# A change to a kernel

A Trainium2 kernel in raw Bass. Each change is traced through the code before it is run; then its result is given, and at the end why.

## The inputs

From the reference program:

~~~python
kernel_name = 'mk_xattn_seq_d2_seqx_r4_b05c26'
~~~

The reference program's inputs, by name, type and shape:

~~~text
x: float32 [16, 512, 256]
ctx_1024: float32 [16, 1601, 256]
mask_BxSxS2_ik1: int32 [16, 512, 1601]
mask_1xS2_bf0: bool [1, 1601]
L0_xattn_Wq: float32 [256, 256]
L0_xattn_bq: float32 [256]
L0_xattn_Wk: float32 [256, 256]
L0_xattn_bk: float32 [256]
L0_xattn_Wv: float32 [256, 256]
L0_xattn_bv: float32 [256]
L0_xattn_Wo: float32 [256, 256]
L0_xattn_bo: float32 [256]
L0_xattn_ln_g: float32 [256]
L0_xattn_ln_b: float32 [256]
L1_xattn_m_norm_w: float32 [256]
L1_xattn_in_proj_w: float32 [256, 1288]
L1_xattn_conv_w: float32 [768, 4]
L1_xattn_conv_b: float32 [768]
L1_xattn_dt_bias: float32 [8]
L1_xattn_A_log: float32 [8]
L1_xattn_D_skip: float32 [8]
L1_xattn_gnorm_w: float32 [512]
L1_xattn_out_proj_w: float32 [512, 256]
L1_xattn_ca_ln_w: float32 [256]
L1_xattn_ca_ln_b: float32 [256]
L1_xattn_Wq: float32 [256, 256]
L1_xattn_Wk: float32 [256, 256]
L1_xattn_Wv: float32 [256, 256]
L1_xattn_Wo: float32 [256, 256]
~~~

## The kernel

This version passes the check below. Parts that the changes do not touch are left out, as marked.

~~~python
from contextlib import ExitStack
import concourse.bass as bass
from concourse import mybir
F32 = mybir.dt.float32
BF16 = mybir.dt.bfloat16
F32R = mybir.dt.float32r
I32 = mybir.dt.int32
U8 = mybir.dt.uint8
ALU = mybir.AluOpType
ACT = mybir.ActivationFunctionType
AX = mybir.AxisListType
P = 128
H0, HD0 = 16, 16
H1, HD1 = 8, 32
GH = 4
G0, G1 = H0 // GH, H1 // GH
# ... lines 17 to 19 left out
TAPS = 4
MASKED = -(2.0 ** 100)
PADDED = -(2.0 ** 120)
EPS = 1e-5
NPART = 3
# ... lines 25 to 33 left out
def xattn_mamba(nc, x, xt, ctxt, mask, maskt, mask1, wq0, bq0, wk0, bk0, wv0, bv0, wo0, bo0, ln_g, ln_b,
                norm_w, w_in, conv_w, conv_b, dt_bias, a_log, d_skip, gnorm_w, w_out, ca_w, ca_b,
                wq1, wk1, wv1, wo1, out):
    B, T, D = x.shape
    S = ctxt.shape[2]
    QT = T // P
    DT = D // P
# ... lines 41 to 46 left out
    CHUNKS = [(c, min(CW, SE - c)) for c in range(0, SE, CW)]
    KCH = [(c, min(CW, S - c)) for c in range(0, S, CW)]
    NC = len(CHUNKS)
# ... lines 50 to 52 left out
    RAW = GH * QT * NC
    NENT = G0 * (RAW + 1) + NC + 1
    NCOUNT = G0 * (RAW + 1)
# ... lines 56 to 62 stand in the diff
    DCONST = 16
    LEAD = 1
# ... lines 65 to 67 left out
    NROWS = GH + 1 + 3 + 2 * G1 + G0 - 1
    SPN = 7 + len(ATANH) + 2
    CORDER = [XT, XT + 1] + list(range(XT))
    with ExitStack() as ctx:
        def sb(name, shape, dt):
            return ctx.enter_context(nc.sbuf_tensor(name, shape, dt))
        def sem(name):
            return ctx.enter_context(nc.semaphore(name))
# ... lines 76 to 94 left out
        keep1_c = cols[:, 64:65]
        small = sb("small", [P, 4], F32)
        ident = sb("ident", [P, P], F32)
        identb = sb("identb", [P, P], BF16)
        upto = sb("upto", [P, P], F32)
        after = sb("after", [P, P], F32)
        ones = sb("ones", [P, P], F32)
        pick0 = sb("pick0", [P, 32], F32)
        pick1 = sb("pick1", [P, 32], F32)
        sel = sb("sel", [P, QT, P], F32)
        rsm = sb("rsm", [P, P], F32)
        neghalf = sb("neghalf", [P, 4], F32)
        ctxs = sb("ctxs", [P, DT, S], F32)
        xres = sb("xres", [P, QT, D], F32)
# ... lines 109 to 120 left out
        stats = sb("stats", [P, QT, 6], F32)
        moments = sb("moments", [P, QT, 2], F32)
        rstd = sb("rstd", [P, 3, QT], F32)
# ... lines 124 to 143 left out
        wq1_s = at("wq1_s", [P, DT, D], F32)
# ... lines 145 to 161 left out
        QS1 = [by_head(qst[:, 2 * g:2 * g + 2, :].rearrange("p a n -> p (a n)")) for g in range(G1)]
        base = place[0]
        PR = at("PR", [P, 2, GH, T], F32)
        q1hl = at_offset("q1hl", [P, DT, NPART1, T], F32R, base + GH * T * 4)
# ... lines 166 to 178 left out
        xs1 = zs[:, 0:2, :].rearrange("p a (b d) -> p (a b) d", d=D)
        xn = at("xn", [P, DT, T], F32)
# ... lines 181 to 207 left out
        ps = ctx.enter_context(nc.psum_tensor("ps", [P, 8, 512], F32))
# ... lines 209 to 218 left out
        s_proj = sem("s_proj")
# ... lines 220 to 226 left out
        s_slot = sem("s_slot")
        s_k1pad = sem("s_k1pad")
# ... lines 229 to 235 stand in the diff
        s_nm1 = sem("s_nm1")
        s_mrow1 = sem("s_mrow1")
        s_mload1 = [sem(f"s_mload1_{g}") for g in range(G1)]
        s_stack = [sem(f"s_stack{i}") for i in range(G0)]
        s_mload = [sem(f"s_mload{i}") for i in range(G0)]
# ... lines 241 to 305 left out
        s_h = sem("s_h")
        s_g = sem("s_g")
        s_g2 = sem("s_g2")
        s_op = sem("s_op")
        s_gr1 = sem("s_gr1")
        s_gr = sem("s_gr")
        s_blk = sem("s_blk")
        s_st1 = sem("s_st1")
        s_mom1 = sem("s_mom1")
        s_rstd1 = sem("s_rstd1")
        s_xs1 = sem("s_xs1")
        s_xst1 = sem("s_xst1")
        s_xn1 = sem("s_xn1")
        s_fin = sem("s_fin")
        s_out = sem("s_out")
        def alone(eng):
            eng.nop(nofuse=True)
        V_LN = (KT - 4) * 3 // 4 + 1
        V_IN = KT - 4 - V_LN
        PJ = []
        for layer in range(2):
            q = [(layer, "q", i) for i in range(DT)]
            k = [[(layer, "k", (i, c)) for c in range(NC)] for i in range(DT)]
            v = [(layer, "v", i) for i in range(KT)]
            if layer == 0:
                FRONT, BACK, V0 = q + k[0], k[1], v
# ... lines 332 to 338 stand in the diff
        NREST, NREST0 = len(rest_index), len(FRONT + BACK)
# ... lines 340 to 344 left out
        pj_bank = {}
        for n, item in enumerate(FRONT):
            pj_bank[item] = 6 + n % 2
        for item in V0:
# ... lines 349 to 356 stand in the diff
                ENTRIES.append(("raw", gi, k))
# ... lines 358 to 366 left out
        for kind, _, _ in ENTRIES:
# ... lines 368 to 389 left out
        ENTRIES1 = [("raw", 0, k) for k in range(UNITS)]
        ENTRIES1 += [("raw", 1, k) for k in range(4)] + [("turn", 0, 0)]
        ENTRIES1 += [("raw", 1, k) for k in range(4, UNITS)]
# ... lines 393 to 408 stand in the diff
            return 4 if gi == G0 - 1 and half == 1 and t % 2 == 1 else 2 * half
        PIECES = [(0, i, c, n) for i in range(QT) for c, n in KCH]
        PIECES += [(1, i, 0, T) for i in range(KT - 1)] + [(1, KT - 1, 0, T // 2), (1, KT - 1, T // 2, T // 2)]
# ... lines 412 to 414 left out
        def piece_dram(b, piece):
            kind, i, c, n = piece
            if kind == 0:
                return mask[b, i * P:(i + 1) * P, c:c + n], P, n
# ... lines 419 to 424 stand in the diff
            nload = 0
            for dst, src in (
# ... lines 427 to 432 left out
                (bv_s[:, :], bv0.unsqueeze(0).broadcast_to([P, D])),
                (bo_s[:, :], bo0.unsqueeze(0).broadcast_to([P, D])),
                (lng_s[:, :], ln_g.unsqueeze(0).broadcast_to([P, D])),
# ... lines 436 to 459 left out
            def load_pieces(b, bnext, lo, hi, first):
                for n in range(lo, hi):
                    src, rows, w = piece_dram(bnext, PIECES[n])
                    if not first or n >= 2:
                        sp.wait_ge(s_conv, n - 1 if first else (b + 1) * NPIECE + n - 1)
# ... lines 465 to 470 left out
            def stack(b, gi):
# ... lines 472 to 474 left out
                if gi == 0:
                    sp.dma_start(KS[0][KROWS:SROWS, :, :], krows.rearrange("r (h s) -> r h s", h=GH))\
                        .then_inc(s_stack[0], 16)
                for n, (kpart, qpart) in enumerate(TERMS):
                    sp.dma_start(KS[gi][HD0 * n:HD0 * (n + 1), :, 0:S], khl[p0:p0 + 64, kpart, 0:S])\
                        .then_inc(s_stack[gi], 16)
                for n, (kpart, qpart) in enumerate(TERMS):
                    sp.dma_start(QS[gi][HD0 * n:HD0 * (n + 1), :, :], qhl[p0:p0 + 64, blk, qpart, :])\
                        .then_inc(s_stack[gi], 16)
            def maxima_row(b, gi):
                sp.wait_ge(s_mrow, b * G0 + gi + 1)
                alone(sp)
                sp.dma_start(QS[gi][KROWS:SROWS, :, :], mrow[gi % 2][:, :]).then_inc(s_mload[gi], 16)
            def stack_k1(b, g, half):
                sp.wait_ge(s_restfree, rests(b, K1[NC * g + NC // 2 * (half + 1) - 1]) + 1)
                alone(sp)
                lo, hi = KHALF[half]
                for n, (kpart, qpart) in enumerate(TERMS1):
                    sp.dma_start(f(KS1[g][HD1 * n:HD1 * (n + 1), :, lo:hi]), f(khl1[:, kpart, lo:hi]))\
                        .then_inc(s_k1[g][half], 16)
            def rows_q1(b):
                sp.wait_ge(s_yp, LEAD + (b + 1) * QT)
# ... lines 497 to 509 stand in the diff
            sp.wait_ge(s_dconst, DCONST)
# ... lines 511 to 513 left out
            sp.dma_start(qrows1[0:NPART, :], vbuf[0:NPART, 0:GH * T]).then_inc(s_rows, 16)
            for h in range(2):
                sp.dma_start(qrows1[NPART:NPART + 1, h * GH * T // 2:(h + 1) * GH * T // 2], m1src[1:2, 0:GH * T // 2])\
                    .then_inc(s_rows, 16)
            sp.wait_ge(s_rows, 16 * (GH + 1 + 3))
            for g in range(G1):
# ... lines 520 to 522 left out
            sp.wait_ge(s_rows, 16 * (GH + 1 + 3 + 2 * G1))
# ... lines 524 to 533 left out
            with sp.Fori(0, B) as b:
                bn = (b + 1) % B
                sp.wait_ge(s_out, LEAD + b * 16 * QT)
                alone(sp)
                sp.dma_start(xres[:, :, :], x[b].rearrange("(i p) d -> p i d", p=P)).then_inc(s_x, 16)
# ... lines 539 to 548 left out
                for g in range(G1):
# ... lines 550 to 553 left out
                alone(sp)
                load_xt(bn)
                sp.wait_ge(s_vfree, (b + 1) * KT)
# ... lines 557 to 564 stand in the diff
                stack(b + 1, 0)
                load_pieces(b, bn, QT * NC, NPIECE, False)
                sp.wait_ge(s_pv, LEAD + b * NG * KT + G0 * KT + KT)
                alone(sp)
# ... lines 569 to 571 left out
                alone(sp)
                stack(b + 1, 2)
                for i in range(QT):
                    sp.wait_ge(s_fin, LEAD + b * QT + i + 1)
                    alone(sp)
                    sp.dma_start(out[b, i * P:(i + 1) * P, :], xres[:, i, :]).then_inc(s_out, 16)
            sp.wait_ge(s_out, LEAD + B * QT * 16)
            sp.wait_ge(s_ctx, (B + 1) * 16)
            sp.wait_ge(s_xt, (B + 1) * 16)
            sp.wait_ge(s_mload[0], LEAD + (B + 1) * 16)
            for gi in range(3):
                sp.wait_ge(s_stack[gi], LEAD + (B + 1) * STACK[gi])
        @block.gpsimd
        def _(pool):
            nc.gpsimd.memset(wo0_s[:, :, :], 0.0).then_inc(s_const, 1)
            nc.gpsimd.memset(ident[:, :], 0.0).then_inc(s_const, 1)
            nc.gpsimd.memset(ones[:, :], 1.0).then_inc(s_const, 1)
            nc.gpsimd.memset(pick0[:, :], 0.0).then_inc(s_const, 1)
            nc.gpsimd.memset(pick1[:, :], 0.0).then_inc(s_const, 1)
            nc.gpsimd.memset(sel[:, :, :], 0.0).then_inc(s_const, 1)
            nc.gpsimd.memset(neghalf[:, :], -0.5).then_inc(s_const, 1)
# ... lines 593 to 608 left out
            def convert(n, count):
                kind, i, c, w = PIECES[n]
# ... lines 611 to 661 left out
            with pool.Fori(0, B) as b:
# ... lines 663 to 667 left out
                for i in range(QT):
                    nc.gpsimd.tensor_tensor(xres[:, i, :], xres[:, i, :], bo_s[:, :], ALU.add).then_inc(s_xb, 1)
# ... lines 670 to 678 left out
                nc.gpsimd.tensor_scalar(rstd[:, 0, :], moments[:, :, 1], EPS, 1.0, ALU.add, ALU.mult).then_inc(s_ve, 1)
                pool.wait_ge(s_ve, b + 1)
                nc.gpsimd.tensor_tensor(rstd[:, 0, :], rstd[:, 0, :], neghalf[:, :], ALU.pow).then_inc(s_rstd, 1)
# ... lines 682 to 709 left out
                def scale_u(c):
                    n = b * QT + c + 1
                    pool.wait_ge(s_g2, n)
                    alone(pool)
                    nc.gpsimd.tensor_scalar(rstd[:, 2, c:c + 1], ssq[:, c:c + 1], 0.25 / DI, EPS, ALU.mult, ALU.add)\
                        .then_inc(s_gr1, 1)
                    pool.wait_ge(s_gr1, n)
                    nc.gpsimd.tensor_tensor(rstd[:, 2, c:c + 1], rstd[:, 2, c:c + 1], neghalf[:, c:c + 1], ALU.pow)\
                        .then_inc(s_gr, 1)
                for c in range(QT - 1):
# ... lines 720 to 728 left out
                    if c > 0:
                        pool.wait_ge(s_zi, b * (QT - 1) + c)
                        nc.gpsimd.tensor_tensor(
                            Hst[:, :].rearrange("p (h e) -> p h e", h=HM),
                            Hst[:, :].rearrange("p (h e) -> p h e", h=HM),
# ... lines 734 to 750 stand in the diff
                pool.wait_ge(s_vfix, 1 + 2 * (b + 1))
                def piece(n):
# ... lines 753 to 759 stand in the diff
                    piece(n)
                n = PIECE2
# ... lines 762 to 778 left out
        def _(pe):
# ... lines 780 to 782 left out
            def project(b, item, bank, before):
                layer, kind, i = item
# ... lines 785 to 808 left out
                mm.then_inc(s_proj, 1)
            def left(b, e):
# ... lines 811 to 816 left out
                elif ENTRIES[e][0] == "turn1":
                    pe.wait_ge(s_mrow1, b * G1)
                else:
                    pe.wait_ge(s_rawfree, LEAD + b * NCOUNT + counted[e] + 1)
            def entry(b, e):
                kind, gi, k = ENTRIES[e]
                bank = 4 + e % 2
                if kind == "raw" and k == 0:
                    pe.wait_ge(s_stack[gi], LEAD + (b + 1) * STACK[gi])
# ... lines 826 to 830 left out
                if kind == "turn1":
                    pe.wait_ge(s_nm1, b * G1)
                    pe.transpose(ps[0:NPART1 * 16, bank, 0:P], f(nm1[:, :]), ident[:, :]).then_inc(s_t1, 1)
# ... lines 834 to 839 left out
                h, i, c = k // (QT * NC), k // NC % QT, k % NC
                c0, w = CHUNKS[c]
                pe.matmul(ps[:, bank, 0:w], QS[gi][0:KROWS, h, i * P:(i + 1) * P], KS[gi][0:KROWS, h, c0:c0 + w],
                          start=True, stop=True).then_inc(s_raw, 1)
            def entry1(b, n):
                kind, g, k = ENTRIES1[n]
                bank = 2 * (n % NSETS)
                if kind == "raw" and k == 0:
# ... lines 848 to 854 stand in the diff
                    pe.wait_ge(s_nm1, b * G1 + g + 1)
# ... lines 856 to 862 stand in the diff
            def scores(b, gi, t, between):
# ... lines 864 to 889 left out
            def times_v(b, gi, t, between):
                if t == 0:
# ... lines 892 to 895 left out
                    if gi > G0:
                        pe.wait_ge(s_scopy, b * G1 + gi - G0)
# ... lines 898 to 918 left out
            def sums(b, gi):
# ... lines 920 to 925 left out
                else:
                    pe.wait_ge(s_scopy, b * G1 + gi - G0 + 1)
# ... lines 928 to 944 left out
            def group(b, gi):
# ... lines 946 to 952 left out
                if gi < G0:
                    pe.wait_ge(s_mload[gi], LEAD + (b + 1) * 16)
                    pe.wait_ge(s_stack[gi], LEAD + (b + 1) * STACK[gi])
                    pe.wait_ge(s_slot, b * G0 + gi + 1)
                else:
                    pe.wait_ge(s_mload1[gi - G0], LEAD + (b + 1) * 16 * NPART1)
# ... lines 959 to 991 left out
            for first in (s_pv, s_yp):
                pe.nop(nofuse=True).then_inc(first, LEAD)
            pe.wait_ge(s_xt, 16)
            pe.wait_ge(s_ctx, 16)
            for n, item in enumerate(FRONT):
                project(0, item, pj_bank[item], FRONT[n - 2] if n >= 2 else None)
            for e in ALONE0:
                entry(0, e)
            with pe.Fori(0, B) as b:
# ... lines 1001 to 1004 left out
                project_out(wo0_s, 0, G0 - 1, G0, range(1, 2))
# ... lines 1006 to 1017 stand in the diff
                        item = second.pop(0)
                        project(b, item, pj_bank[item], SECOND[k - 2] if k >= 2 else None)
# ... lines 1020 to 1032 left out
                pe.wait_ge(s_xn, DT * (b + 1))
                for j in range(1 + NCH + XT):
                    bank = (2 + j) % 4
# ... lines 1036 to 1068 left out
                for c in range(QT - 1):
                    cs = slice(c * P, (c + 1) * P)
                    mm = pe.transpose(ps[:, 7, cs], xc[:, NCH - 2, cs], ident[:, :])
                mm.then_inc(s_bt, 1)
                def x_tokens(c):
# ... lines 1074 to 1076 left out
                    else:
                        pe.wait_ge(s_dx, b * QT + c)
# ... lines 1079 to 1085 stand in the diff
                    else:
                        pe.wait_ge(s_ut, b * QT + c)
# ... lines 1088 to 1093 stand in the diff
                    elif c == 1:
                        pe.wait_ge(s_btok, b + 1)
                    elif c == 2:
                        pe.wait_ge(s_GM, b + 1)
                    for k in range(XT):
                        mm = pe.matmul(ps[:, OUT_BANK[c], 0:D], yt[:, k, c * P:(c + 1) * P], wout_s[:, k, :],
                                       start=(k == 0), stop=(k == XT - 1))
                    mm.then_inc(s_op, 1)
                x_tokens(0)
                for c in range(QT):
                    cs = slice(c * P, (c + 1) * P)
                    nb = b * QT + c
                    if c > 0:
                        pe.wait_ge(s_h, LEAD + b * (QT - 1) + c)
# ... lines 1108 to 1127 left out
                    if c < QT - 1:
# ... lines 1129 to 1133 left out
                        else:
                            pe.wait_ge(s_h, LEAD + b * (QT - 1) + c)
# ... lines 1136 to 1158 stand in the diff
                    item = front.pop(0)
                    if n == 0:
                        pe.wait_ge(s_xt, 16 * (b + 2))
# ... lines 1162 to 1174 stand in the diff
                pe.wait_ge(s_norm, LEAD + b * NG + NG - 1)
                pe.wait_ge(s_p, (b + 1) * NG * KT * 2)
# ... lines 1177 to 1179 left out
                project_out(wo1_s, 0, G1 - 1, G1, range(1), 4)
                spread(b, NG - 1)
                pe.wait_ge(s_ctxn, LEAD + b * NG + NG)
                project_out(wo1_s, 0, G1 - 1, G1, range(1, QT - 1), 4)
# ... lines 1184 to 1187 left out
        def _(act):
# ... lines 1189 to 1191 left out
            def take(b, item, bank):
                layer, kind, i = item
                n = rests(b, item)
                if kind == "q":
                    for slot in (2 * i, 2 * i + 1):
                        act.wait_ge(s_stack[slot], LEAD + b * STACK[slot])
                    dst, src, r, bias = qhl[:, i, 0, :], ps[:, bank, 0:T], rest[:, 0:T], bq_c[:, i:i + 1]
                else:
                    c, w = KCH[i[1]]
                    src, r = ps[:, bank, 0:w], rest[:, 0:w]
                    if layer == 0:
                        for slot in range(2):
                            if i[0] == 0:
                                act.wait_ge(s_stack[2 + slot], LEAD + b * STACK[2 + slot])
                            else:
                                act.wait_ge(s_stack[slot], LEAD + (b + 1) * STACK[slot])
                        if i[0] == 0:
                            for g in range(G1):
                                for half in range(2):
                                    act.wait_ge(s_k1[g][half], LEAD + b * STACK1)
                        dst, bias = khl[:, 0, c:c + w], bk_c[:, i[0]:i[0] + 1]
                    else:
                        if i[0] == 0:
                            for slot in range(2, G0):
                                act.wait_ge(s_stack[slot], LEAD + (b + 1) * STACK[slot])
                        else:
                            act.wait_ge(s_k1[0][i[1] // (NC // 2)], LEAD + (b + 1) * STACK1)
                        dst, bias = khl1[:, 0, c:c + w], 0.0
                act.wait_ge(s_proj, b * NPJ + pj_index[item] + 1)
                nc.scalar.activation(dst, src, ACT.Identity, bias=bias)
                if not isinstance(n, int) or n > 0:
                    act.wait_ge(s_restfree, n)
                nc.scalar.activation(r, src, ACT.Identity, bias=bias).then_inc(s_rest, 1)
            def take_second(b, item):
                layer, kind, i = item
                if kind == "k":
                    take(b, item, pj_bank[item])
                    return
# ... lines 1230 to 1239 stand in the diff
                                     ps[:, 4:6, :].rearrange("p a n -> p (a n)"), ACT.Exp).then_inc(s_Ld, 1)
            def maxima_row1(b, g):
                act.wait_ge(s_mrow1, b * G1 + g + 1)
                alone(act)
                for e in range(NPART1):
                    nc.scalar.dma_start(f(QS1[g][MROW1 + 1 + e:MROW1 + 2 + e, :, :]), f(mrow1[16 * e:16 * e + 16, :]))\
                        .then_inc(s_mload1[g], 16)
            def exponentials(b, gi):
                scale = (HD0 if gi < G0 else HD1) ** -0.5
                for t in range(KT):
# ... lines 1250 to 1253 left out
                    for half in range(2):
# ... lines 1255 to 1257 left out
                        bank = head_bank(gi, t, half)
                        nc.scalar.activation(PR[:, t % 2, 2 * half:2 * half + 2, :], ps[:, bank:bank + 2, :],
                                             ACT.Exp, scale=scale).then_inc(s_p, 1)
# ... lines 1261 to 1264 left out
                if gi >= G0:
                    act.wait_ge(s_norm, LEAD + b * NG + gi)
                    nc.scalar.activation(rs[:, :], ps[:, 7, :], ACT.Copy).then_inc(s_scopy, 1)
                nc.scalar.activation(ctxn[:, g, :], ps[:, 6, :], ACT.Copy).then_inc(s_ctxn, 1)
# ... lines 1269 to 1273 left out
            with act.Fori(0, B) as b:
# ... lines 1275 to 1282 left out
                for k in range(DT):
                    nc.scalar.activation(xn[:, k, :], ps[:, k, :], ACT.Copy, scale=nw_c[:, k:k + 1]).then_inc(s_xn, 1)
# ... lines 1285 to 1287 left out
                def copy_raw(n):
                    ch, bank = CORDER[n], (3 + n) % 4
# ... lines 1290 to 1294 left out
                    nc.scalar.activation(xc[:, ch, :], ps[:, bank, :], ACT.Identity, bias=cb_c[:, ch:ch + 1],
                                         scale=cw_c[:, ch * TAPS + TAPS - 1:(ch + 1) * TAPS])
# ... lines 1297 to 1335 left out
                nc.scalar.activation(btok[:, :, :].rearrange("p c n -> p (c n)"), ps[:, 7, 0:(QT - 1) * P], ACT.Copy)\
                    .then_inc(s_btok, 1)
                for c in range(QT):
                    act.wait_ge(s_g, b * QT + c + 1)
                    nc.scalar.activation(th[:, c % 2, :], ug[:, c % 2, :], ACT.Square, accum_out=ssq[:, c:c + 1])\
                        .then_inc(s_g2, 1)
# ... lines 1342 to 1355 stand in the diff
                for g in range(G1):
                    exponentials(b, G0 + g)
        @block.vector
        def _(dve):
# ... lines 1360 to 1378 left out
            const(nc.vector.tensor_scalar(keep1_c, small[:, 0:1], -1.0, 1.0, ALU.mult, ALU.add))
            dve.wait_ge(s_dconst, nconst[0])
            const(nc.vector.tensor_scalar(m1src[0:1, 0:S], mask1_s[0:1, :], keep1_c[0:1, :], MASKED, ALU.mult, ALU.mult))
# ... lines 1382 to 1384 left out
            def take_v0(b, i):
                dve.wait_ge(s_proj, b * NPJ + pj_index[V0[i]] + 1)
                rows = P if i < KT - 1 else LAST
                nc.vector.tensor_tensor(
# ... lines 1389 to 1399 stand in the diff
                dve.wait_ge(s_rawfree, LEAD + b * NCOUNT + counted[e] + 1)
                nc.vector.tensor_reduce(mxr[:, :], mx[:, :, :].rearrange("p c n -> p n c"), AX.X, ALU.max)\
                    .then_inc(s_mx, 1)
                part = [nm0[:, 16 * e:16 * e + 16] for e in range(NPART)]
# ... lines 1404 to 1406 left out
                nc.vector.tensor_scalar(part[0], mxr[:, :], -1.0, None, ALU.mult).then_inc(s_mx, 1)
                dve.wait_ge(s_mx, n * NMX + 2)
                nc.vector.scalar_tensor_tensor(out=mrest[:, :], in0=mxr[:, :], scalar=-1.0, in1=part[0], op0=ALU.mult,
                                               op1=ALU.subtract).then_inc(s_mx, 1)
                dve.wait_ge(s_mx, n * NMX + 3)
                nc.vector.tensor_copy(part[1], mrest[:, :]).then_inc(s_mx, 1)
                dve.wait_ge(s_mx, n * NMX + 4)
                nc.vector.tensor_tensor(part[2], mrest[:, :], part[1], ALU.subtract).then_inc(s_nm, 1)
            def entry(b, e):
                kind, gi, k = ENTRIES[e]
# ... lines 1417 to 1419 left out
                if kind == "turn1":
                    dve.wait_ge(s_t1, b)
                    dve.wait_ge(s_mload1[0], LEAD + b * 16 * NPART1)
# ... lines 1423 to 1425 left out
                if kind == "turn":
                    before = gi - 2 if gi >= 2 else gi + 2
                    dve.wait_ge(s_mload[before], LEAD + (b + (1 if gi >= 2 else 0)) * 16)
# ... lines 1429 to 1440 left out
            def maxima1(b, g, n):
                m = b * G1 + g
                dve.wait_ge(s_r1free, LEAD + b * NENT1 + n + 1)
# ... lines 1444 to 1448 left out
                nc.vector.scalar_tensor_tensor(out=nm1[:, 16:32], in0=mxr[:, :], scalar=-1.0, in1=f(nm1[:, 0:16]),
                                               op0=ALU.mult, op1=ALU.subtract).then_inc(s_nm1, 1)
            def entry1(b, n):
                kind, g, k = ENTRIES1[n]
                bank = 2 * (n % NSETS)
                dve.wait_ge(s_r1, b * NENT1 + n + 1)
                if kind == "turn":
                    dve.wait_ge(s_mload1[1], LEAD + b * 16 * NPART1)
                    nc.vector.tensor_copy(mrow1[:, :], ps[0:NPART1 * 16, bank, 0:P]).then_inc(s_mrow1, 1)
                    dve.wait_ge(s_mrow1, b * G1 + g + 1)
                    nc.vector.memset(small[:, 1:2], 0.0).then_inc(s_r1free, 1)
                    return
                h, i, c, _ = raw1_place(k)
# ... lines 1462 to 1484 left out
            def group(b, gi):
                pos = gi - G0 if gi >= G0 else gi + G1
                be = b + 1 if gi >= G0 else b
                for t in range(KT + 1):
                    if gi == G0 - 1 and t < KT:
                        bank = head_bank(gi, t, 1)
# ... lines 1491 to 1511 left out
            with dve.Fori(0, B) as b:
# ... lines 1513 to 1532 left out
                for i in range(QT):
# ... lines 1534 to 1537 left out
                    nc.vector.tensor_tensor_reduce(xs[:, i, :], xres[:, i, :], xres[:, i, :], 1.0, 0.0, ALU.mult,
                                                   ALU.add, stats[:, i, 0:1]).then_inc(s_sq, 1)
# ... lines 1540 to 1597 left out
                for n in range(XT):
                    dve.wait_ge(s_zth, b * XT + n + 1)
                    nc.vector.scalar_tensor_tensor(out=zs[:, n, :], in0=th[:, n % 2, :], scalar=1.0,
                                                   in1=ps[:, (3 + NCH + n) % 4, :], op0=ALU.add, op1=ALU.mult)\
                        .then_inc(s_zs, 1)
                dve.wait_ge(s_xc, NCH * (b + 1))
                dve.wait_ge(s_zs, XT * (b + 1))
                def masked_windows(c):
# ... lines 1606 to 1611 stand in the diff
                dve.wait_ge(s_GM, b + 1)
                masked_windows(0)
                for c in range(QT):
# ... lines 1615 to 1626 left out
                    if c > 0:
# ... lines 1628 to 1631 left out
                            dve.wait_ge(s_g2, nb - 1)
                        nc.vector.tensor_tensor(u.rearrange("p (h e) -> p h e", h=HM),
# ... lines 1634 to 1639 stand in the diff
                        dve.wait_ge(s_tj, b * (QT - 1) + c)
                        nc.vector.tensor_tensor(u, u, zs[:, c, :], ALU.mult).then_inc(s_g, 1)
# ... lines 1642 to 1644 left out
                    if c < QT - 1:
                        dve.wait_ge(s_hp, b * (QT - 1) + c + 1)
                        if c == 0:
                            nc.vector.tensor_copy(Hst[:, :], ps[:, 4, :]).then_inc(s_h, 1)
# ... lines 1649 to 1676 stand in the diff
                for g in range(G1):
                    group(b, G0 + g)
                inverse(b, NG - 1)
                normalize(b, NG - 1)
                for i in range(QT):
                    dve.wait_ge(s_o, b * 2 * QT + QT + i + 1)
                    nc.vector.tensor_tensor(xres[:, i, :], ps[:, 4 + i, 0:D], xres[:, i, :], ALU.add).then_inc(s_fin, 1)
# ... lines 1684 to 1718 left out
~~~

## The check

Each version is built for the chip and then run in the instruction-level simulator with its race detector on. The run must end, and the outputs must be finite and agree with the reference within bounds. A version can fail by a data race, a semaphore race, a deadlock, NaN or inf, wrong values, a read of memory that it has not written, or a refusal by the build. The simulator fills memory that was never written with NaN and refuses most reads of bytes that still belong to an earlier tile.

## Change 1, to the kernel above

~~~diff
--- before.py
+++ after.py
@@ -56,7 +56,7 @@
     UNITS = GH * QT * NC // 2
     NENT1 = G1 * UNITS + 1
     NPJ0 = DT + NC + NC + KT
-    NPJ = 2 * NPJ0
+    NPJ = 2 * NPJ0 - DT
     NPIECE = QT * NC + KT + 1
     NCH = 2 * DI // P // 2 + 2
     XT = DI // P
@@ -229,7 +229,8 @@
         s_q1hi = sem("s_q1hi")
         s_q1 = sem("s_q1")
         s_k1 = [[sem(f"s_k1_{g}_{e}") for e in range(2)] for g in range(G1)]
-        s_qs1 = [sem(f"s_qs1_{g}") for g in range(G1)]
+        s_qs1 = [[sem(f"s_qs1_{g}_{p}") for p in range(2)] for g in range(G1)]
+        s_qp1 = sem("s_qp1")
         s_r1 = sem("s_r1")
         s_r1free = sem("s_r1free")
         s_mx1 = sem("s_mx1")
@@ -332,7 +333,7 @@
                 PJ += FRONT + BACK + V0
             else:
                 SECOND, LASTQ = v[:V_LN] + k[0] + v[V_LN:KT - 3] + k[1] + v[KT - 3:], q
-                PJ += SECOND + LASTQ
+                PJ += SECOND
         pj_index = {item: n for n, item in enumerate(PJ)}
         K1 = [item for item in SECOND if item[1] == "k"]
         rest_index = {item: n for n, item in enumerate(K1 + FRONT + BACK)}
@@ -349,8 +350,6 @@
             pj_bank[item] = 7
         for n, item in enumerate(SECOND):
             pj_bank[item] = 6 + n % 2
-        for n, item in enumerate(LASTQ):
-            pj_bank[item] = n % 2
         ENTRIES = []
         for gi in range(G0):
             for k in range(RAW):
@@ -393,16 +392,22 @@
         NSETS = 3
         assert len(ENTRIES1) == NENT1
         def raw1_place(k):
-            h, i, c = k // (QT * NC // 2), k // (NC // 2) % QT, k % (NC // 2)
+            part, k = k // (UNITS // NHALF), k % (UNITS // NHALF)
+            h, i, c = k // (HT * NC // 2), part * HT + k // (NC // 2) % HT, k % (NC // 2)
             return h, i, c, (PAIRED[2 * c], PAIRED[2 * c + 1])
         OUT_BANK = [5, 7, 6, 3]
-        XT1_BANK = [2, 4]
+        XT1_BANK = [4, 2]
+        Q1_BANK = [[5, 7], [0, 1]]
+        NHALF = 2
+        IDLE = 6
+        HW = T // NHALF
+        HT = QT // NHALF
         FILL0 = V_LN + 1
         FILL_AT = [1] * (NCH + XT) + [3]
         assert FILL0 + sum(FILL_AT) == KT + 2 * NC
         STACK = [2 * len(TERMS) * 16 + (16 if gi == 0 else 0) for gi in range(G0)]
         STACK1 = len(TERMS1) * 16
-        STACKQ1 = STACK1 + 16
+        STACKQ1 = [STACK1 + 16, STACK1]
         KHALF = [(0, KCH[NC // 2][0]), (KCH[NC // 2][0], S)]
         NMX = 4
         def head_bank(gi, t, half):
@@ -419,6 +424,7 @@
             rows = P if i < KT - 1 else LAST
             return maskt[b, i * P:i * P + rows, c:c + n], rows, n
         FRONT_EVERY = 7
+        TWICE = 20
         block = ctx.enter_context(nc.Block())
         @block.sync
         def _(sp):
@@ -497,13 +503,15 @@
                 alone(sp)
                 for g in range(G1):
                     sp.dma_start(f(QS1[g][KROWS1:MROW1 + 1, :, :]), qrows1.rearrange("r (h t) -> r h t", h=GH))\
-                        .then_inc(s_qs1[g], 16)
-            def stack_q1(b, g):
-                sp.wait_ge(s_q1, b * DT + g + 1)
+                        .then_inc(s_qs1[g][0], 16)
+            def stack_q1(b, part, g):
+                sp.wait_ge(s_q1, (b * NHALF + part) * DT + g + 1)
                 alone(sp)
+                cols1 = slice(part * HW, (part + 1) * HW)
                 for n, (kpart, qpart) in enumerate(TERMS1):
-                    sp.dma_start(f(QS1[g][HD1 * n:HD1 * (n + 1), :, :]), f(q1hl[:, g, qpart, :])).then_inc(s_qs1[g], 16)
-            for first in (*s_stack, *s_mload, *s_k1[0], *s_k1[1], *s_qs1, *s_mload1, s_out):
+                    sp.dma_start(f(QS1[g][HD1 * n:HD1 * (n + 1), :, cols1]), f(q1hl[:, g, qpart, cols1]))\
+                        .then_inc(s_qs1[g][part], 16)
+            for first in (*s_stack, *s_mload, *s_k1[0], *s_k1[1], *s_qs1[0], *s_qs1[1], *s_mload1, s_out):
                 sp.nop(nofuse=True).then_inc(first, LEAD)
             load_ctx(0)
             load_xt(0)
@@ -557,8 +565,9 @@
                 alone(sp)
                 load_ctx(bn)
                 rows_q1(b)
-                for g in range(G1):
-                    stack_q1(b, g)
+                for part in range(NHALF):
+                    for g in range(G1):
+                        stack_q1(b, part, g)
                 load_pieces(b, bn, PIECE1, QT * NC, False)
                 sp.wait_ge(s_restfree, rests(b + 1, FRONT[-1]) + 1)
                 alone(sp)
@@ -734,17 +743,21 @@
                             dec[:, 1, c * HM:(c + 1) * HM].unsqueeze(2).broadcast_to([P, HM, PD]), ALU.mult)\
                             .then_inc(s_hs, 1)
                         scale_u(c - 1)
-                scale_u(QT - 2)
-                scale_u(QT - 1)
-                for part in range(2):
-                    n, cols3 = 2 * b + part + 1, (slice(0, QT - 1), slice(QT - 1, QT))[part]
-                    pool.wait_ge(s_mom1, QT * b + QT - 1 + part)
+                def deviation1(i):
+                    n = QT * b + i + 1
+                    pool.wait_ge(s_mom1, n)
                     alone(pool)
-                    nc.gpsimd.tensor_scalar(rstd[:, 0, cols3], moments[:, cols3, 1], EPS, 1.0, ALU.add, ALU.mult)\
+                    nc.gpsimd.tensor_scalar(rstd[:, 0, i:i + 1], moments[:, i:i + 1, 1], EPS, 1.0, ALU.add, ALU.mult)\
                         .then_inc(s_ve1, 1)
                     pool.wait_ge(s_ve1, n)
-                    nc.gpsimd.tensor_tensor(rstd[:, 0, cols3], rstd[:, 0, cols3], neghalf[:, cols3], ALU.pow)\
+                    nc.gpsimd.tensor_tensor(rstd[:, 0, i:i + 1], rstd[:, 0, i:i + 1], neghalf[:, i:i + 1], ALU.pow)\
                         .then_inc(s_rstd1, 1)
+                deviation1(0)
+                scale_u(QT - 2)
+                deviation1(1)
+                scale_u(QT - 1)
+                deviation1(2)
+                deviation1(3)
                 pool.wait_ge(s_g2, QT * (b + 1))
                 alone(pool)
                 pad_masks()
@@ -753,7 +766,7 @@
                     convert(n, (b + 1) * 16 * HALF + 16 * (n // 2 + 1))
                 for n in range(PIECE1):
                     piece(n)
-                pool.wait_ge(s_q1hi, (b + 1) * DT)
+                pool.wait_ge(s_q1hi, (b + 1) * DT * NHALF)
                 alone(pool)
                 zero_pads(0)
                 for n in range(PIECE1, PIECE2):
@@ -848,7 +861,9 @@
                     for half in range(2):
                         pe.wait_ge(s_k1[g][half], LEAD + (b + 1) * STACK1)
                     pe.wait_ge(s_k1pad, G1 * (b + 2))
-                    pe.wait_ge(s_qs1[g], LEAD + (b + 1) * STACKQ1)
+                    pe.wait_ge(s_qs1[g][0], LEAD + (b + 1) * STACKQ1[0])
+                if kind == "raw" and k == UNITS // NHALF:
+                    pe.wait_ge(s_qs1[g][1], LEAD + (b + 1) * STACKQ1[1])
                 if n >= NSETS:
                     pe.wait_ge(s_r1free, LEAD + b * NENT1 + n - NSETS + 1)
                 if kind == "turn":
@@ -856,7 +871,7 @@
                     pe.transpose(ps[0:NPART1 * 16, bank, 0:P], f(nm1[:, :]), ident[:, :]).then_inc(s_r1, 1)
                     return
                 h, i, _, cc = raw1_place(k)
-                for e in range(2):
+                for e in (0, 1) * (2 if n >= NENT1 - TWICE else 1):
                     mm = pe.matmul(ps[:, bank + e, 0:CW], QS1[g][0:MROW1 + 1, h, i * P:(i + 1) * P],
                                    KS1[g][0:MROW1 + 1, h, cc[e]:cc[e] + CW], start=True, stop=True)
                 mm.then_inc(s_r1, 1)
@@ -1006,12 +1021,6 @@
                 sums(b, G0 - 1)
                 pe.wait_ge(s_wl, 16 * NRELOAD * (b + 1))
                 second = list(SECOND)
-                def project_q1(item, lo, hi):
-                    i = item[2]
-                    for k in range(DT):
-                        mm = pe.matmul(ps[:, pj_bank[item], lo:hi], wq1_s[:, k, i * P:(i + 1) * P], xn[:, k, lo:hi],
-                                       start=(k == 0), stop=(k == DT - 1))
-                    return mm
                 def fill(n):
                     for _ in range(n):
                         k = len(SECOND) - len(second)
@@ -1079,7 +1088,7 @@
                     for i in range(XT):
                         mm = pe.transpose(ps[:, 1, i * P:(i + 1) * P], xc[:, i, c * P:(c + 1) * P], ident[:, :])
                     mm.then_inc(s_tok, 1)
-                def project_block(c):
+                def project_block(c, beside_copy=None):
                     pe.wait_ge(s_g, b * QT + c + 1)
                     if c == 0:
                         pe.wait_ge(s_zs, XT * (b + 1))
@@ -1088,6 +1097,8 @@
                     for i in range(XT):
                         mm = pe.transpose(ps[:, 0, i * P:(i + 1) * P], ug[:, c % 2, i * P:(i + 1) * P], ident[:, :])
                     mm.then_inc(s_gt, 1)
+                    if beside_copy is not None:
+                        beside_copy()
                     pe.wait_ge(s_ut, b * QT + c + 1)
                     if c == 0:
                         pe.wait_ge(s_Ld, QT * (b + 1))
@@ -1136,23 +1147,33 @@
                         pe.matmul(ps[:, 4, :], btok[:, c, :], dx2[:, :], start=True, stop=True).then_inc(s_hp, 1)
                     if c > 0:
                         project_block(c - 1)
+                def idle(n, bank):
+                    for _ in range(n):
+                        pe.matmul(ps[:, bank, 0:2 * P], ones[:, :], sel[:, 0:2, :], start=True, stop=True)
+                def transposes1(part):
+                    for i in range(part * HT, (part + 1) * HT):
+                        pe.wait_ge(s_xs1, b * QT + i + 1)
+                        for k in range(DT):
+                            col = k * HW + (i - part * HT) * P
+                            mm = pe.transpose(ps[:, XT1_BANK[part], col:col + P], xs1[:, i, k * P:(k + 1) * P], ident[:, :])
+                    mm.then_inc(s_xst1, 1)
+                def queries1(part):
+                    pe.wait_ge(s_xn1, (NHALF * b + part + 1) * DT)
+                    for n, item in enumerate(LASTQ):
+                        for k in range(DT):
+                            mm = pe.matmul(ps[:, Q1_BANK[part][n], 0:HW], wq1_s[:, k, n * P:(n + 1) * P],
+                                           xn[:, k, part * HW:(part + 1) * HW], start=(k == 0), stop=(k == DT - 1))
+                        mm.then_inc(s_qp1, 1)
                 pe.wait_ge(s_ti, (b + 1) * (QT - 1))
-                project_block(QT - 1)
+                pe.wait_ge(s_h, LEAD + (b + 1) * (QT - 1))
+                project_block(QT - 1, lambda: transposes1(0))
+                queries1(0)
                 pe.wait_ge(s_tj, (b + 1) * (QT - 1))
-                pe.wait_ge(s_h, LEAD + (b + 1) * (QT - 1))
-                for i in range(QT):
-                    pe.wait_ge(s_xs1, b * QT + i + 1)
-                    for k in range(DT):
-                        mm = pe.transpose(ps[:, XT1_BANK[k], i * P:(i + 1) * P], xs1[:, i, k * P:(k + 1) * P], ident[:, :])
-                    if i >= QT - 2:
-                        mm.then_inc(s_xst1, 1)
-                    if i == QT - 2:
-                        pe.wait_ge(s_xn1, 2 * DT * b + DT)
-                        for item in LASTQ:
-                            project_q1(item, 0, i * P + P)
-                pe.wait_ge(s_xn1, 2 * DT * (b + 1))
-                for item in LASTQ:
-                    project_q1(item, (QT - 1) * P, T).then_inc(s_proj, 1)
+                idle(2, 1)
+                transposes1(1)
+                idle(2, 1)
+                queries1(1)
+                idle(IDLE, 6)
                 front = list(FRONT)
                 def forward():
                     n = len(FRONT) - len(front)
@@ -1162,13 +1183,14 @@
                         pe.wait_ge(s_ctx, 16 * (b + 2))
                         pe.wait_ge(s_vfree, (b + 1) * KT)
                     project(b + 1, item, pj_bank[item], FRONT[n - 2] if n >= 2 else None)
-                pe.wait_ge(s_q1, (b + 1) * DT)
+                pe.wait_ge(s_q1, (b + 1) * DT * NHALF)
                 for n in range(NENT1):
                     entry1(b, n)
                     if n % FRONT_EVERY == FRONT_EVERY - 1 and front:
                         forward()
                 assert not front
                 pe.wait_ge(s_rest, rests(b + 1, FRONT[-1]) + 1)
+                idle(4, 7)
                 pe.wait_ge(s_r1free, LEAD + (b + 1) * NENT1)
                 for g in range(G1):
                     group(b, G0 + g)
@@ -1230,10 +1252,11 @@
                 act.wait_ge(s_proj, b * NPJ + pj_index[item] + 1)
                 rows = P if i < KT - 1 else LAST
                 nc.scalar.activation(v1[0:rows, i, :], ps[0:rows, pj_bank[item], 0:D], ACT.Copy).then_inc(s_vfree, 1)
-            def take_q1(b, item):
-                act.wait_ge(s_proj, b * NPJ + pj_index[item] + 1)
-                nc.scalar.activation(q1hl[:, item[2], 0, :], ps[:, pj_bank[item], 0:T], ACT.Copy, scale=keep1_c)\
-                    .then_inc(s_q1hi, 1)
+            def take_q1(b, part, item):
+                i, cols1 = item[2], slice(part * HW, (part + 1) * HW)
+                act.wait_ge(s_qp1, (b * NHALF + part) * DT + i + 1)
+                nc.scalar.activation(q1hl[:, i, 0, cols1], ps[:, Q1_BANK[part][i], 0:HW], ACT.Copy,
+                                     scale=keep1_c).then_inc(s_q1hi, 1)
             def window_decays(b, c):
                 act.wait_ge(s_D, b * QT + c + 1)
                 nc.scalar.activation(window(c).rearrange("p h t -> p (h t)"),
@@ -1342,14 +1365,14 @@
                     act.wait_ge(s_gt, b * QT + c + 1)
                     nc.scalar.activation(yt[:, :, c * P:(c + 1) * P], ps[:, 0, :].rearrange("p (a n) -> p a n", a=XT),
                                          ACT.Copy).then_inc(s_ut, 1)
-                for part in range(2):
-                    cols3 = (slice(0, (QT - 1) * P), slice((QT - 1) * P, T))[part]
-                    act.wait_ge(s_xst1, 2 * b + part + 1)
+                for part in range(NHALF):
+                    act.wait_ge(s_xst1, NHALF * b + part + 1)
                     for k in range(DT):
-                        nc.scalar.activation(xn[:, k, cols3], ps[:, XT1_BANK[k], cols3], ACT.Identity,
+                        nc.scalar.activation(xn[:, k, part * HW:(part + 1) * HW],
+                                             ps[:, XT1_BANK[part], k * HW:(k + 1) * HW], ACT.Identity,
                                              bias=cab_c[:, k:k + 1], scale=caw_c[:, k:k + 1]).then_inc(s_xn1, 1)
-                for item in LASTQ:
-                    take_q1(b, item)
+                    for item in LASTQ:
+                        take_q1(b, part, item)
                 for n, item in enumerate(FRONT):
                     take(b + 1, item, pj_bank[item])
                 maxima_row1(b, 0)
@@ -1389,11 +1412,12 @@
                     v0[0:rows, i, 0:H0 * VW].rearrange("p (h c) -> p h c", c=VW)[:, :, 0:HD0],
                     ps[0:rows, 7, 0:D].rearrange("p (h c) -> p h c", c=HD0),
                     bv_s[0:rows, :].rearrange("p (h c) -> p h c", c=HD0), ALU.add).then_inc(s_projfree, 1)
-            def low_q1(b, item):
-                i = item[2]
-                dve.wait_ge(s_q1hi, b * DT + i + 1)
-                nc.vector.scalar_tensor_tensor(out=q1hl[:, i, 1, :], in0=ps[:, pj_bank[item], 0:T], scalar=keep1_c,
-                                               in1=f(q1hl[:, i, 0, :]), op0=ALU.mult, op1=ALU.subtract)\
+            def low_q1(b, part, item):
+                i, cols1 = item[2], slice(part * HW, (part + 1) * HW)
+                dve.wait_ge(s_q1hi, (b * NHALF + part) * DT + i + 1)
+                nc.vector.scalar_tensor_tensor(out=q1hl[:, i, 1, cols1], in0=ps[:, Q1_BANK[part][i], 0:HW],
+                                               scalar=keep1_c, in1=f(q1hl[:, i, 0, cols1]), op0=ALU.mult,
+                                               op1=ALU.subtract)\
                     .then_inc(s_q1, 1)
             def maxima(b, gi, e):
                 n = b * G0 + gi
@@ -1606,6 +1630,22 @@
                     dve.wait_ge(s_Ld, b * QT + c + 1)
                     nc.vector.tensor_tensor(window(c), window(c), GM[:, c, :].unsqueeze(1).broadcast_to([P, HM, P]),
                                             ALU.mult).then_inc(s_M, 1)
+                def block_out(i):
+                    n = b * QT + i + 1
+                    dve.wait_ge(s_op, n)
+                    dve.wait_ge(s_gr, n)
+                    nc.vector.scalar_tensor_tensor(out=xres[:, i, :], in0=ps[:, OUT_BANK[i], 0:D], scalar=rstd[:, 2, i:i + 1],
+                                                   in1=xres[:, i, :], op0=ALU.mult, op1=ALU.add).then_inc(s_blk, 1)
+                    dve.wait_ge(s_blk, n)
+                    nc.vector.bn_stats(stats[:, i, :], xres[:, i, :]).then_inc(s_st1, 1)
+                    dve.wait_ge(s_st1, n)
+                    alone(dve)
+                    nc.vector.bn_aggr(moments[:, i, :], stats[:, i, :]).then_inc(s_mom1, 1)
+                def rows_out(i):
+                    dve.wait_ge(s_rstd1, b * QT + i + 1)
+                    dve.wait_ge(s_mom1, b * QT + i + 1)
+                    nc.vector.tensor_scalar(xs1[:, i, :], xres[:, i, :], moments[:, i, 0:1], rstd[:, 0, i:i + 1],
+                                            ALU.subtract, ALU.mult).then_inc(s_xs1, 1)
                 dve.wait_ge(s_G, b + 1)
                 nc.vector.tensor_tensor(GM[:, :, :], ps[:, 6, :].rearrange("p (c t) -> p c t", c=QT),
                                         upto[:, :].unsqueeze(1).broadcast_to([P, QT, P]), ALU.mult).then_inc(s_GM, 1)
@@ -1634,6 +1674,8 @@
                                                 ps[:, 3, :].rearrange("p (h e) -> p h e", h=HM),
                                                 dec[:, 2, c * HM:(c + 1) * HM].unsqueeze(2).broadcast_to([P, HM, PD]),
                                                 ALU.mult).then_inc(s_ti, 1)
+                        if c > 1:
+                            block_out(c - 2)
                         dve.wait_ge(s_yp, LEAD + nb + 1)
                         dve.wait_ge(s_ti, b * (QT - 1) + c)
                         nc.vector.tensor_tensor(u, ps[:, 2, :], u, ALU.add).then_inc(s_tj, 1)
@@ -1649,28 +1691,17 @@
                         else:
                             dve.wait_ge(s_hs, b * (QT - 2) + c)
                             nc.vector.tensor_tensor(Hst[:, :], ps[:, 4, :], Hst[:, :], ALU.add).then_inc(s_h, 1)
-                def block_out(i):
-                    n = b * QT + i + 1
-                    dve.wait_ge(s_op, n)
-                    dve.wait_ge(s_gr, n)
-                    nc.vector.scalar_tensor_tensor(out=xres[:, i, :], in0=ps[:, OUT_BANK[i], 0:D], scalar=rstd[:, 2, i:i + 1],
-                                                   in1=xres[:, i, :], op0=ALU.mult, op1=ALU.add).then_inc(s_blk, 1)
-                    dve.wait_ge(s_blk, n)
-                    nc.vector.bn_stats(stats[:, i, :], xres[:, i, :]).then_inc(s_st1, 1)
-                    dve.wait_ge(s_st1, n)
-                    alone(dve)
-                    nc.vector.bn_aggr(moments[:, i, :], stats[:, i, :]).then_inc(s_mom1, 1)
-                def rows_out(i):
-                    dve.wait_ge(s_rstd1, 2 * b + i // (QT - 1) + 1)
-                    dve.wait_ge(s_mom1, b * QT + i + 1)
-                    nc.vector.tensor_scalar(xs1[:, i, :], xres[:, i, :], moments[:, i, 0:1], rstd[:, 0, i:i + 1],
-                                            ALU.subtract, ALU.mult).then_inc(s_xs1, 1)
-                for i in range(QT):
-                    block_out(i)
-                for i in range(QT):
-                    rows_out(i)
+                            if c == 2:
+                                rows_out(0)
+                rows_out(1)
+                block_out(2)
+                block_out(3)
+                rows_out(2)
                 for item in LASTQ:
-                    low_q1(b, item)
+                    low_q1(b, 0, item)
+                rows_out(3)
+                for item in LASTQ:
+                    low_q1(b, 1, item)
                 for n in range(NENT1):
                     entry1(b, n)
                 dve.wait_ge(s_conv, (b + 1) * NPIECE + QT * NC)
~~~

### Trace

1. The hunks, in order.
- `NPJ` loses `DT`; `PJ` loses `LASTQ`; `pj_bank` loses `LASTQ`.
- `s_qs1` becomes `[g][part]`; `s_qp1` is new.
- `raw1_place` puts the token half outermost. `XT1_BANK=[4,2]`, `Q1_BANK=[[5,7],[0,1]]`, `HW`, `HT`, `STACKQ1` list, `TWICE` are new.
- SP: `stack_q1` works by half. Pool: `deviation1(i)` replaces two column groups.
- PE: `entry1` repeats late matmuls; `project_q1` goes; `transposes1`, `queries1`, `idle` arrive, one of them inside `project_block(QT-1)`.
- ACT: `xn` and `take_q1` by half. DVE: `block_out(0)`, `block_out(1)` and `rows_out(0)` move into the chunk loop; `low_q1` by half.

2. Counts. `PJ` holds layer 0 (DT+2NC+KT) and layer 1 without its DT queries: 2*NPJ0-DT, equal to `NPJ`. `project` raises `s_proj` for exactly those items; queries raise `s_qp1` instead, DT per half. `take_q1` waits for `(2b+part)*2+i+1`: for b=0 that is 1,2 then 3,4, matching `queries1`. The remaining printed uses of `pj_index` and `pj_bank` name `V0`, `SECOND`, `FRONT` or `BACK` items. These agree.

3. `s_qs1[g][0]` starts at LEAD and gains 16 for the rows plus 16 per term; `[g][1]` gains 16 per term. `STACKQ1=[STACK1+16, STACK1]` matches, so each wait is for the full sum. `s_q1` and `s_q1hi` now rise by 4 a trip, and the printed waiters use `DT*NHALF`. Pads on Pool therefore still follow the last high part.

4. `raw1_place`. GH=4, QT=4, so UNITS=8NC and each half has 4NC units. `HT*NC//2`=NC gives h=0..3; i=part*2+(0 or 1); c covers NC//2. First: h0,i0. At k=4NC: h0,i2. Last: h3,i3. Every triple occurs once. PE waits for `[g][1]` at `k == UNITS // NHALF`, precisely the first i≥2, whose columns start at 256. SP may still be writing columns 256..511 while PE reads 0..255; those are disjoint. The DVE body after the unpacking is left out; the order change affects only where each maximum lands, through h,i,c.

5. Does moving `block_out` into the loop close a wait cycle? DVE at c=2 waits for `s_op` 1 and `s_gr` 1. `s_op` 1 is from `project_block(0)`, in PE's trip c=1, needing `s_g` 1 and `s_ut` 1. `s_gr` 1 is Pool's `scale_u(0)` in its trip c=1. Neither needs DVE's c=2 tail. At c=3, `block_out(1)` needs `s_op` 2 (PE trip 2) and `scale_u(1)` (Pool trip 2, `s_g2` 2). PE trip 2 needs `s_g` 2 and the state from DVE c=1. No cycle.

6. `rows_out(0)` ends DVE trip 2, after `s_h` 3 is raised, so PE trip 3's wait for `s_h` is not held by it. It needs `s_rstd1` 1: Pool's `deviation1(0)`, directly after its loop, needs `s_mom1` 1, given by `block_out(0)`. Then Pool runs `scale_u(2)` (ACT square c=2), `deviation1(1)` (`s_mom1` 2, in DVE trip 3), and `scale_u(3)`. DVE trip 3 waits for nothing from those.

7. The nested call. PE's `project_block(3)` raises `s_gt` 4, then waits for `s_xs1` 1 and 2. `rows_out(1)` comes after DVE's loop and needs `s_rstd1` 2, given before `scale_u(3)`. PE then takes `s_ut` 4 and raises `s_op` 4, which `block_out(3)` needs; `scale_u(3)` needs `s_g2` 4, already within ACT's loop. `low_q1(b,0)` then needs ACT's high part, which follows `queries1(0)`; PE reaches that before waiting for `s_xs1` 4. `rows_out(3)` follows, `transposes1(1)` proceeds. The chain ends.

8. PSUM. Bank 4 for `transposes1(0)`: last read by DVE's state add, and `s_h` LEAD+3 is waited just before. Banks 5 and 7 for `queries1(0)` hold outputs 0 and 1; `s_xn1` follows `s_xs1` 2, and `rows_out(1)` waits for `s_mom1` 2, after both reads. Bank 2: `s_tj` 3. Bank 0: `s_ut` 4. Bank 1 under `idle(2, 1)`: the token rows feed chunk 3's product, `s_yp`, which `tj` waits for; `s_tj` 3 is waited. The Trainium skill's PSUM page makes two engines in one bank × quadrant a collision even for reads, so `take_q1` against `low_q1` matters: item 0 is read by DVE only after `s_q1hi`, while ACT is on the other bank.

9. `idle(IDLE, 6)` overwrites bank 6, output 2. `queries1(1)` needed `s_xn1` 4, hence `s_xs1` 4, hence `block_out(2)`. `idle(4, 7)` follows `s_rest` for the last FRONT item; `take` reads that bank on ACT and raises `s_rest` with its last read. Entries use banks 0..5 only. Before entry n=0..2, PE waits for all `s_q1`, which orders block_out(3) on bank 3, xn copies on 2 and 4, and queries on 0, 1, 5.

10. Operands of `idle`: `ones` as 128x128 and `sel[:, 0:2, :]`, 256 columns of F32, both filled as constants; output `0:2 * P` is 1 KiB, within a bank. Its result is always overwritten with `start=True`. The doubled `entry1` matmuls also use `start=True`, so repeating them replaces, and the Trainium skill's PSUM page says `first_mm` overwrites. The increment sits on the fourth.

11. Layout of transposes: col = k*256+(i-2*part)*128, at most 384; ACT reads `k*HW:(k+1)*HW` into `xn[:, k, part*HW:...]`. Consistent; `queries1` takes the same columns.

12. Aliases. `xs1` lies on `zs[:, 0:2, :]`: with D=256, rows 0,1 cover zs chunk 0 and rows 2,3 chunk 1. `rows_out(0)` comes in trip 2, after `block_out(0)` waited for the product built from gate 0. Rows 2,3 come after chunk 3. That reading is safe. `stats`, `moments`, `rstd[:, 0, :]` from the first norm were consumed before the projections.

13. Newly early: ACT writes `xn` half 0 while PE may still be reading `yt` and `wout_s` for output 3, because `s_xst1` now precedes that matmul. Whether `xn` shares bytes with `yt` is decided in left-out placement lines; no printed line shows overlap. `q1hl`, laid inside `PR`'s range, is written only after `s_qp1`, which follows output 3 in PE's in-order matmuls, so the chunk buffers are finished.

14. Weighing. Counts, bank reuse and wait chains close in the printed code. The riskiest new access is the query write to banks 5 and 7, closed by `dve.wait_ge(s_mom1, b * QT + i + 1)` ahead of `rows_out(1)`; the residual doubt is `xn` beside `yt`. The forecast is a pass.

Verdict before the run: it passes the check (chance of passing: 77 in 100).

### Result

The version passed the check. It also gave the right result on a Trainium2 chip.

## Why change 1 passed

A near version failed with a data race:

~~~text
PsumBankConflict: PSUM bank conflict (core 0): Activation READ(ps) and the earlier PE WRITE(ps) both use PSUM bank 5, partitions 0-31, and nothing orders them: the earlier instruction is PE instruction #1158 and engine Activation is only synchronized with PE instructions through #1156.
Prior Instruction I-3961 :  PE Matmult out=[dt.float32@ps_set+2816:[[4096, 128], [1, 256]]] in=[dt.float32@xn_68_set+512:[[1024, 128], [1, 256]], dt.float32@wq1_s_53_set+384:[[512, 128], [1, 128]]] start_tensor_calc=False stop_tensor_calc=True tile_size=(128, 128) tile_position=(0, 0)  update:S[s_qp1]++1
[cut]
~~~

From that version to this one:

~~~diff
--- before.py
+++ after.py
@@ -398,5 +398,5 @@
         OUT_BANK = [5, 7, 6, 3]
         XT1_BANK = [4, 2]
-        Q1_BANK = [5, 1]
+        Q1_BANK = [[5, 7], [0, 1]]
         NHALF = 2
         IDLE = 6
@@ -1162,5 +1162,5 @@
                     for n, item in enumerate(LASTQ):
                         for k in range(DT):
-                            mm = pe.matmul(ps[:, Q1_BANK[part], n * HW:(n + 1) * HW], wq1_s[:, k, n * P:(n + 1) * P],
+                            mm = pe.matmul(ps[:, Q1_BANK[part][n], 0:HW], wq1_s[:, k, n * P:(n + 1) * P],
                                            xn[:, k, part * HW:(part + 1) * HW], start=(k == 0), stop=(k == DT - 1))
                         mm.then_inc(s_qp1, 1)
@@ -1256,5 +1256,5 @@
                 i, cols1 = item[2], slice(part * HW, (part + 1) * HW)
                 act.wait_ge(s_qp1, (b * NHALF + part) * DT + i + 1)
-                nc.scalar.activation(q1hl[:, i, 0, cols1], ps[:, Q1_BANK[part], i * HW:(i + 1) * HW], ACT.Copy,
+                nc.scalar.activation(q1hl[:, i, 0, cols1], ps[:, Q1_BANK[part][i], 0:HW], ACT.Copy,
                                      scale=keep1_c).then_inc(s_q1hi, 1)
             def window_decays(b, c):
@@ -1416,5 +1416,5 @@
                 i, cols1 = item[2], slice(part * HW, (part + 1) * HW)
                 dve.wait_ge(s_q1hi, (b * NHALF + part) * DT + i + 1)
-                nc.vector.scalar_tensor_tensor(out=q1hl[:, i, 1, cols1], in0=ps[:, Q1_BANK[part], i * HW:(i + 1) * HW],
+                nc.vector.scalar_tensor_tensor(out=q1hl[:, i, 1, cols1], in0=ps[:, Q1_BANK[part][i], 0:HW],
                                                scalar=keep1_c, in1=f(q1hl[:, i, 0, cols1]), op0=ALU.mult,
                                                op1=ALU.subtract)\
~~~

The tightest place is the pair of query projections in one half. In `queries1`, PE issues the matmuls of item 1 right after those of item 0 and waits for nothing in between. `take_q1` on ACT begins to read item 0 as soon as `s_qp1` counts it. So PE writes one query while ACT reads the other.

What keeps this right is `Q1_BANK = [[5, 7], [0, 1]]`, used as `ps[:, Q1_BANK[part][n], 0:HW]`: the two items sit in different banks. The near version had `Q1_BANK = [5, 1]` and put item n at `n * HW:(n + 1) * HW` of one bank.

Its message fits exactly. The PE output at 2816 is 5*512+256, so bank 5, item 1. `start_tensor_calc=False stop_tensor_calc=True` marks the second of two k matmuls, #1158, while ACT is ordered only through #1156, the last matmul of item 0.

Disjoint columns do not help. The Trainium skill's PSUM page says that two engines in one bank × quadrant collide even then, and the message names the bank and partitions 0-31. The DVE read in `low_q1` beside ACT's read of item 1 was likely exposed in the same way, and so was half 1 in bank 1; the message names neither pair.

The trace in hindsight. Step 8 decided it, but only in part: it cites the bank × quadrant rule and separates `take_q1` from `low_q1` because "ACT is on the other bank". It does not name the pair that the near run hit, PE writing item 1 while ACT reads item 0; the same line, `Q1_BANK = [[5, 7], [0, 1]]`, closes both.

Step 13's open doubt, `xn` written while PE may still read `yt`, rests on left-out placement lines; the simulator pass shows no race there. Step 13's placement of `q1hl` and step 12's remark on `stats`, `moments` and `rstd` being consumed also lean on left-out lines. The chip's right result is a separate observation.

To carry over. When a change splits a PSUM product into pieces that one engine reads while PE writes the next without a wait, check that the pieces lie in different banks (or quadrants); disjoint columns of one bank are not enough.
